# A change to a kernel

A Trainium2 kernel in raw Bass. Each change is traced through the code before it is run; then its result is given, and at the end why.

## The inputs

From the reference program:

~~~python
kernel_name = 'mk_sandwich_d1_jaxref_r2_9c4913'
~~~

The reference program's inputs, by name, type and shape:

~~~text
L0_attn_x: float32 [4, 2048, 512]
L0_attn_Wq: float32 [512, 512]
L0_attn_Wk: float32 [512, 512]
L0_attn_Wv: float32 [512, 512]
L0_attn_Wg: float32 [512, 512]
L0_attn_Wb: float32 [512, 512]
L0_attn_Wa: float32 [16, 512]
L0_attn_dt_bias: float32 [16]
L0_attn_A_log: float32 [16]
L0_attn_norm_w: float32 [32]
L0_attn_Wo: float32 [512, 512]
L0_attn_bo: float32 [512]
L0_ffn_col_emb: float32 [16, 512]
L0_ffn_gate_w1: float32 [512, 256]
L0_ffn_gate_b1: float32 [256]
L0_ffn_gate_w2: float32 [256, 16]
L0_ffn_gate_b2: float32 [16]
L0_ffn_W_cols: float32 [16, 512, 128]
L0_ffn_b_cols: float32 [16, 128]
L0_ffn_proj_w: float32 [2048, 512]
L0_ffn_proj_b: float32 [512]
L0_ffn_ln_g: float32 [512]
L0_ffn_ln_b: float32 [512]
~~~

## The kernel

This version passes the check below. Parts that the changes do not touch are left out, as marked.

~~~python
import math
from contextlib import ExitStack
import concourse.bass as bass
from concourse import mybir
F32 = mybir.dt.float32
I32 = mybir.dt.int32
U32 = mybir.dt.uint32
ALU = mybir.AluOpType
ACT = mybir.ActivationFunctionType
AX = mybir.AxisListType
B, L, D = 4, 2048, 512
H, DH = 16, 32
P = 128
KD = D // P
HP = P // DH
T = 64
NT = L // T
BL = P // T
TB = B // BL
BT = B * T
C = DH
NC = T // C
CS = C // 2
G = KD * B
NP = 5
E, N = 16, 128
HID = 256
ROWS = B * L
XSW = D + 4
SHARE = ROWS + 2 * P
PADROW = E // 2 * SHARE
MQ = 4
NM = -(-(ROWS // P + E - 1) // MQ) * MQ
RSQRT_GUESS = float(0x5f3759df)
NEG = -1.0e30
WID = [CS - 1 - s for s in range(CS - 1)]
PACKS = [(0, 1, 14), (2, 3, 10), (4, 5, 6), (7, 8, 9, 11, 12, 13)]
ORDER = [s for pack in PACKS for s in pack]
OFF = [G * sum(WID[s] for s in ORDER[:ORDER.index(t)]) for t in range(CS - 1)]
NPAIR = G * sum(WID)
GU = G // 2
NW = 3
TURNS = [("pair", 0, 1, i) for i in range(len(PACKS))] + [
# ... lines 44 to 50 left out
BANK = {use: n % NW for n, use in enumerate(TURNS)}
class Chain:
    def __init__(self, eng, sem):
        self.eng, self.sem, self.n = eng, sem, 0
    def __call__(self, ins, behind=0):
        self.n += 1
        ins.then_inc(self.sem, 1)
        self.eng.wait_ge(self.sem, self.n - behind)
    def restart(self):
        self.eng.sem_inc(self.sem, -self.n)
        self.n = 0
def sandwich_kernel(nc, x, w_in, wa, dt_bias, a_log, norm_w, wo, bo, col_emb, gw1, gb1, gw2, gb2,
                    w_cols, b_cols, proj_w, proj_b, ln_g, ln_b,
                    c_sq, c_sel, c_mask, c_iota, c_pad, c_tok, c_row, c_col, out, xs_dram):
    with ExitStack() as ctx:
        def sb(name, shape, dt=F32):
            return ctx.enter_context(nc.sbuf_tensor(name, shape, dt))
        def ps(name, shape):
            return ctx.enter_context(nc.psum_tensor(name, shape, F32))
        def sem(name):
            return ctx.enter_context(nc.semaphore(name))
# ... lines 72 to 105 left out
        eg = sb("eg", [P, G, T])
# ... lines 107 to 116 left out
        A = [sb(f"A{c}", [P, G, 2, C]) for c in range(NC)]
# ... lines 118 to 121 left out
        S = sb("S", [P, G, DH])
        Sd = sb("Sd", [P, G, DH])
        U = sb("U", [P, G, C])
        Ut = sb("Ut", [P, G, CS])
        oT = sb("oT", [P, G, T])
        ctxT = sb("ctxT", [P, G, T])
        y = sb("y", [P, TB, D])
        x1 = sb("x1", [P, TB, D])
        xfw = sb("xfw", [P, TB, XSW])
        ssq = sb("ssq", [P, TB])
        lt = sb("lt", [P, 6, TB, E])
        l1 = sb("l1", [P, 4, TB])
        oh = sb("oh", [P, TB, E])
        base = sb("base", [P, E])
        slotf = sb("slotf", [P, TB])
        slot = sb("slot", [P, TB], I32)
        tok0 = sb("tok0", [P, TB])
        tokf = sb("tokf", [P, TB])
        ctx_flat = ctxT[:].rearrange("p g t -> p (g t)")
        gsb = qsq[1][:], ctx_flat[:, 0:GU * T]
        gT = qraw[1][:], ctx_flat[:, GU * T:2 * GU * T]
        lax = xt[:].rearrange("p b (h e) -> p b h e", h=H)
        xfT = xn[:].rearrange("p b d -> p (b d)").rearrange("p (k t) -> p k t", k=KD)
        hT = ctx_flat[:, 0:HID // P * BT].rearrange("p (n t) -> p n t", n=HID // P)
        junk = y
        osq = [y[:, hp, :] for hp in range(2)]
        ce = qsq[0][0:E, :]
        tabf = A[0][:].rearrange("p g a t -> p (g a t)")[:, 0:6 * P].rearrange("p (n m) -> p n m", n=6)
        vT_flat, beta_flat, eg_flat, dec_flat = (a[:].rearrange("p g t -> p (g t)") for a in (vT, beta, eg, dec))
        kq_flat = kq[:].rearrange("p g c a t -> p (g c a t)")
        sel_flat = sel[:].rearrange("p s l -> p (s l)")
        w_flat = w_sb[:].rearrange("p k n -> p (k n)")
        def side_by_side(flat, at, n, width):
            return [flat[:, at + i * width:at + (i + 1) * width] for i in range(n)]
        wc = [a.rearrange("p (k n) -> p k n", k=KD) for a in side_by_side(w_flat, 0, MQ, D)]
        pw = side_by_side(w_flat, MQ * D, MQ, D)
        pb_sb, lg_sb, lb_sb = side_by_side(w_flat, 2 * MQ * D, 3, D)
        xs = side_by_side(w_flat, (2 * MQ + 3) * D, MQ, XSW)
        pad = w_flat[:, (2 * MQ + 3) * D + MQ * XSW:(2 * MQ + 3) * D + (MQ + 1) * XSW]
        xsb = [a[:, n * D:(n + 1) * D] for a in (vT_flat, beta_flat) for n in range(2)]
        ya = [a[:, n * D:(n + 1) * D] for a in (eg_flat, dec_flat) for n in range(2)]
        z = side_by_side(sel_flat, 0, MQ, D)
        xsT = [a.rearrange("p (k t) -> p k t", k=KD) for a in side_by_side(kq_flat, 0, 2, D)]
        hm = side_by_side(kq_flat, 2 * D, 2, P)
        tb2, tb3 = (a.rearrange("p (e m) -> p e m", e=E) for a in side_by_side(sel_flat, 0, 2, E * P))
        krow = sb("krow", [P, P])
        col = sb("col", [P, 5, E])
        at = 0
        def in_qr(*shape, dt=F32):
            nonlocal at
            n = math.prod(shape)
            a, at = qr[0][:, at:at + n], at + n
            dims = {f"d{i}": d for i, d in enumerate(shape)}
            names = " ".join(dims)
            return a.bitcast(dt).rearrange(f"p ({names}) -> p {names}", **dims)
        tb = in_qr(3, E)
        tab = in_qr(2, P, dt=I32)
        cnt = in_qr(E, dt=I32)
        toki = in_qr(MQ, dt=I32)
        bc = in_qr(MQ)
        wtok = in_qr(MQ, 2)
        mst = in_qr(2, 6)
        ymv = in_qr(MQ, 2)
        yr = in_qr(MQ)
        zmv = in_qr(MQ, 2)
        zr = in_qr(MQ)
        znm = in_qr(MQ)
        work = [ps(f"work{i}", [P, 512]) for i in range(NW)]
        kkq = ps("kkq", [P, G, 2, C])
        uk = ps("uk", [P, G, C])
        uq = ps("uq", [P, G, C])
        su = ps("su", [P, G, DH])
        kkq_flat = kkq[:].rearrange("p g a t -> p (g a t)")
        m_tp = [w[:] for w in work[0:2]]
        m_hp = [a[:].rearrange("p g t -> p (g t)")[:, 0:P] for a in (uk, uq)]
        m_yp = [kkq_flat[:, n * D:(n + 1) * D] for n in range(2)]
        loaded = sem("loaded")
        dve_step, act_step, pool_step = sem("dve_step"), sem("act_step"), sem("pool_step")
        names = """x_loaded xt_free xres_loaded x1_free x1_ready store_done
            x_norm_ready norm_ready xn_ready xT_full xT_ready alpha_full la_e_ready la_l_ready la_ready lax_ready
            G_full g_copied gT_ready diff_ready dec_ready eg_ready
            qk_full q_sq_ready ss_full q_r_ready qraw_free kq_free kq_ready_pe kq_ready_p
            v_full beta_full gate_full vb_ready beta_ready vb_free gate_ready sg_free
            pair_full pr_copied pr_ready pairs_free kkq_full kkq_free A_ready kt_ready kd_ready kqd_ready
            uk_full uq_free corr_full delT_ready S_ready S_ready_p su_full Sd_ready o_full
            o_sq_ready rms_full o_r_ready ctx_raw o_copied ctx_ready wo_full zn_ready y_ready
            xf_ready xfT_full xfT_ready ss_ready hid_full h_ready logits_full lg_ready sig_ready d_ready e_ready
            oh_ready rank_full slot_ready scat_done
            ce_sq ce_n ce_T base_ready setup_v setup_a table_ready
            m_xs_p m_xsb m_t m_t_free m_xsT m_h m_h_free m_hm m_y m_y_free m_v m_r m_n m_free m_t_done m_wfree m_pad
            """.split()
        s = {n: sem(n) for n in names}
        m_add = [sem(f"m_add{pair}") for pair in range(MQ // 2)]
        m_xs, m_wc = ([sem(f"{n}{u}") for u in range(MQ)] for n in ("m_xs", "m_wc"))
        work_free = [sem(f"work{i}_free") for i in range(NW)]
        def bank(*use):
            return work[BANK[use]][:]
        def bank_free(*use):
            return work_free[BANK[use]]
        def unit(a, hp):
            return a[:, hp * GU:(hp + 1) * GU]
        def flat(a):
            return a.rearrange("p g t -> p (g t)")
        def per_chunk(a):
            return a.rearrange("p (g c t) -> p g c t", g=GU, c=NC)
        block = ctx.enter_context(nc.Block())
        x_v = x.rearrange("(bh bl) (i t) d -> bl i t bh d", bl=BL, t=T)
        out_v = out.rearrange("(bh bl) (i t) d -> bl i t bh d", bl=BL, t=T)
        out_rows = out.rearrange("b l d -> (b l) d")
        loads = [
            (squares[:], c_sq), (sel[:], c_sel), (mask[:], c_mask), (iota[:], c_iota), (tok0[:], c_tok), (krow[:], c_row), (col[:], c_col),
            (w_sb[:], w_in.rearrange("(k p) n -> p k n", p=P)),
            (wa_sb[:], wa.rearrange("(k p) n -> p k n", p=P)),
            (dtb[:], dt_bias.partition_broadcast(P)), (neg_a[:], a_log.partition_broadcast(P)),
            (wo_sb[:], wo.rearrange("(k p) n -> p k n", p=P)), (bo_sb[:], bo.partition_broadcast(P)),
            (gw1_sb[:], gw1.rearrange("(k p) n -> p k n", p=P)),
            (gb1_sb[:], gb1),
            (gw2_sb[:], gw2.rearrange("(k p) n -> p k n", p=P)), (gb2_sb[:], gb2.partition_broadcast(P)),
            (ce, col_emb),
        ] + [(nw[DH * h:DH * h + DH, :], norm_w.rearrange("(p o) -> p o", o=1)) for h in range(HP)]
        ALL = 16 * len(loads)
        @block.sync
        def _(sp):
            for dst, src in loads:
                sp.dma_start(dst, src).then_inc(loaded, 16)
            def load_tokens(i):
                sp.wait_ge(s["xt_free"], 1)
                sp.sem_inc(s["xt_free"], -1)
                for bl in range(BL):
                    sp.dma_start(xt[bl * T:(bl + 1) * T], x_v[bl, bass.ds(i, 1)].rearrange("i t b d -> (i t) b d"))\
                        .then_inc(s["x_loaded"], 16)
            def add_and_store(i):
                sp.wait_ge(s["x1_free"], 1)
                sp.sem_inc(s["x1_free"], -1)
                for bl in range(BL):
                    sp.dma_start(x1[bl * T:(bl + 1) * T], x_v[bl, bass.ds(i, 1)].rearrange("i t b d -> (i t) b d"))\
                        .then_inc(s["xres_loaded"], 16)
                sp.wait_ge(s["x1_ready"], 1)
                sp.sem_inc(s["x1_ready"], -1)
                for bl in range(BL):
                    sp.dma_start(out_v[bl, bass.ds(i, 1)].rearrange("i t b d -> (i t) b d"), x1[bl * T:(bl + 1) * T])\
                        .then_inc(s["store_done"], 16)
                sp.wait_ge(s["store_done"], 16 * BL)
                sp.sem_inc(s["store_done"], -(16 * BL))
            load_tokens(0)
            load_tokens(1)
            with sp.Fori(0, NT - 2) as i:
                load_tokens(i + 2)
                add_and_store(i)
            load_tokens(NT - 1)
# ... lines 272 to 275 left out
            for dst, src in ((pad, c_pad), (pb_sb, proj_b.partition_broadcast(P)), (lg_sb, ln_g.partition_broadcast(P)),
                             (lb_sb, ln_b.partition_broadcast(P))):
                sp.dma_start(dst, src).then_inc(s["m_pad"], 16)
            sp.wait_ge(s["m_pad"], 64)
            sp.sem_inc(s["m_pad"], -64)
            for e in range(E):
                behind = nc.sync.value_load(cnt[0:1, e:e + 1], min_val=0, max_val=PADROW)
                sp.dma_start(xs_dram[bass.ds(behind, P)], pad).then_inc(s["m_pad"], 16)
            sp.dma_start(xs_dram[PADROW:PADROW + P], pad).then_inc(s["m_pad"], 16)
            sp.wait_ge(s["m_pad"], 16 * (E + 1))
            sp.sem_inc(s["m_pad"], -(16 * (E + 1)))
            sp.wait_ge(s["scat_done"], 16 * TB * NT)
            with sp.Fori(0, NM // MQ) as q:
                for u in range(MQ):
                    e_m = nc.sync.value_load(tab[0:1, 0, bass.ds(q * MQ + u, 1)], min_val=0, max_val=E - 1)
                    r_m = nc.sync.value_load(tab[0:1, 1, bass.ds(q * MQ + u, 1)], min_val=0, max_val=PADROW)
                    sp.wait_ge(s["m_free"], 1)
                    sp.sem_inc(s["m_free"], -1)
                    sp.wait_ge(s["m_t_done"], 1)
                    sp.sem_inc(s["m_t_done"], -1)
                    sp.dma_start(xs[u], xs_dram[bass.ds(r_m, P)]).then_inc(m_xs[u], 16)
                    sp.wait_ge(s["m_wfree"], 1)
                    sp.sem_inc(s["m_wfree"], -1)
                    sp.dma_start(wc[u], w_cols[bass.ds(e_m, 1)].rearrange("e (k p) n -> p (e k) n", p=P))\
                        .then_inc(m_wc[u], 16)
# ... lines 301 to 304 left out
        def _(pe):
            def into(*use):
                pe.wait_ge(bank_free(*use), 1)
                pe.sem_inc(bank_free(*use), -1)
                return bank(*use)
            def project(name, j, hp, half):
                use = (name, hp if name != "qk" else 2 * j + hp)
                w = bank(*use) if half else into(*use)
                hg = 2 * hp + half
                for f in range(KD):
                    mm = pe.matmul(w[:, half * BT:(half + 1) * BT], w_sb[:, f, j * D + hg * P:j * D + (hg + 1) * P],
                                   xT[:, f, :], start=(f == 0), stop=(f == KD - 1))
                if half:
                    mm.then_inc(s[name + "_full"], 1)
            def squares_sum(n):
                pe.wait_ge(s["q_sq_ready"], 1)
                pe.sem_inc(s["q_sq_ready"], -1)
                w = into("ss", n)
                pe.matmul(w, blk1, qsq[n % 2][:], start=True, stop=True).then_inc(s["ss_full"], 1)
            def turn(name, src, n):
                w = into(name, n)
                for half in range(2):
                    f = 2 * n + half
                    for tb in range(TB):
                        mm = pe.transpose(w[:, half * BT + tb * P:half * BT + (tb + 1) * P], src[:, tb, f * P:(f + 1) * P], ident)
                mm.then_inc(s[name + "_full"], 1)
            def on_tiles(half, full, product):
                for g in range(half * GU, (half + 1) * GU):
                    for h in range(HP):
                        mm = product(g, slice(DH * h, DH * h + DH), slice(DH * h, DH * h + CS))
                if half and full:
                    mm.then_inc(s[full], 1)
            def key_products(c, half):
                if not half:
                    pe.wait_ge(s["kkq_free"], 1)
                    pe.sem_inc(s["kkq_free"], -1)
                on_tiles(half, "kkq_full", lambda g, q, q_half: pe.matmul(
                    kkq[q, g], kq[q, g, c, 0, :], kq[q, g, c].rearrange("p a t -> p (a t)"), start=True, stop=True))
            def spread_pairs(c, j, i):
                w = into("pair", c, j, i)
                o = 0
                for t0 in PACKS[i]:
                    n = G * WID[t0]
                    mm = pe.matmul(w[:, o:o + n], sel[:, j * CS + t0, :], A[c][:, :, 0, j * CS + t0 + 1:(j + 1) * CS],
                                   start=(o == 0), stop=True, skip_group_check=True)
                    o += n
                mm.then_inc(s["pair_full"], 1)
            def state_to_u(c, half):
                if not half:
                    pe.wait_ge(s["kqd_ready"], 1)
                    pe.sem_inc(s["kqd_ready"], -1)
                    pe.wait_ge(s["S_ready"], 1)
                    pe.sem_inc(s["S_ready"], -1)
                on_tiles(half, "uk_full", lambda g, q, q_half: pe.matmul(
                    uk[q, g], S[q, g, :], kqd[c][q, g, 0, :], start=(g == 0), stop=True, skip_group_check=True))
            def first_half_to_u(c, half):
                if not half:
                    pe.wait_ge(s["delT_ready"], 1)
                    pe.sem_inc(s["delT_ready"], -1)
                on_tiles(half, "corr_full", lambda g, q, q_half: pe.matmul(
                    uk[q, g, CS:C], delT[c][q_half, g, :], A[c][q_half, g, 0, CS:C],
                    start=False, stop=True, skip_group_check=True))
            def state_to_outputs(c, half):
                if not half:
                    pe.wait_ge(s["uq_free"], 1)
                    pe.sem_inc(s["uq_free"], -1)
                on_tiles(half, None, lambda g, q, q_half: pe.matmul(
                    uq[q, g], S[q, g, :], kqd[c][q, g, 1, :], start=(g == 0), stop=True, skip_group_check=True))
            def chunk_to_outputs(c, half):
                on_tiles(half, "o_full", lambda g, q, q_half: pe.matmul(
                    uq[q, g], delT[c][q, g, :], A[c][q, g, 1, :], start=False, stop=True, skip_group_check=True))
            def change_state(c, half):
                if not half:
                    pe.wait_ge(s["delT_ready"], 1)
                    pe.sem_inc(s["delT_ready"], -1)
                    pe.wait_ge(s["kd_ready"], 1)
                    pe.sem_inc(s["kd_ready"], -1)
                on_tiles(half, "su_full", lambda g, q, q_half: pe.matmul(
                    su[q, g, :], kd[c][q, g, :], delT[c][q, g, :], start=True, stop=True))
            def log_alpha(tb):
                w = bank("alpha") if tb else into("alpha")
                for f in range(KD):
                    mm = pe.matmul(w[:, tb * H:(tb + 1) * H], xT[:, f, tb * P:(tb + 1) * P], wa_sb[:, f, :],
                                   start=(f == 0), stop=(f == KD - 1))
                if tb == TB - 1:
                    mm.then_inc(s["alpha_full"], 1)
# ... lines 391 to 399 left out
            def outputs_squares_sum(hp):
                pe.wait_ge(s["o_sq_ready"], 1)
                pe.sem_inc(s["o_sq_ready"], -1)
                w = into("rms", hp)
                pe.matmul(w, blk1, osq[hp], start=True, stop=True).then_inc(s["rms_full"], 1)
            def output_projection(tb):
                w = into("wo", tb)
                for hg in range(KD):
                    mm = pe.matmul(w, flat(ctxT[:, hg * B + tb * BL:hg * B + (tb + 1) * BL, :]), wo_sb[:, hg, :],
                                   start=(hg == 0), stop=(hg == KD - 1))
                mm.then_inc(s["wo_full"], 1)
            def gate_hidden():
                w = into("hid")
                for n in range(HID // P):
                    for f in range(KD):
                        mm = pe.matmul(w[:, n * BT:(n + 1) * BT], gw1_sb[:, f, n * P:(n + 1) * P], xfT[:, f, :],
                                       start=(f == 0), stop=(f == KD - 1))
                mm.then_inc(s["hid_full"], 1)
# ... lines 418 to 602 left out
            with pe.Fori(0, NM // MQ):
                def turn_rows(u):
                    pe.wait_ge(m_xs[u], 16)
                    pe.sem_inc(m_xs[u], -16)
                    pe.sem_inc(s["m_xs_p"], 1)
                    pe.wait_ge(s["m_t_free"], 1)
                    pe.sem_inc(s["m_t_free"], -1)
                    for f in range(KD):
                        mm = pe.transpose(m_tp[u % 2][:, f * P:(f + 1) * P], xs[u][:, f * P:(f + 1) * P], ident)
                    mm.then_inc(s["m_t"], 1)
                def neurons(u):
                    pe.wait_ge(m_wc[u], 48)
                    pe.sem_inc(m_wc[u], -48)
                    pe.wait_ge(s["m_xsT"], 1)
                    pe.sem_inc(s["m_xsT"], -1)
                    pe.wait_ge(s["m_h_free"], 1)
                    pe.sem_inc(s["m_h_free"], -1)
                    for f in range(KD):
                        mm = pe.matmul(m_hp[u % 2], wc[u][:, f, :], xsT[u % 2][:, f, :],
                                       start=(f == 0), stop=(f == KD - 1))
                    mm.then_inc(s["m_h"], 1)
                def columns_result(u):
                    pe.wait_ge(s["m_hm"], 1)
                    pe.sem_inc(s["m_hm"], -1)
                    pe.wait_ge(s["m_y_free"], 1)
                    pe.sem_inc(s["m_y_free"], -1)
                    pe.matmul(m_yp[u % 2], hm[u % 2], pw[u], start=True, stop=True).then_inc(s["m_y"], 1)
                for stage, u in ((turn_rows, 0), (turn_rows, 1), (neurons, 0), (neurons, 1), (turn_rows, 2), (columns_result, 0),
                                 (turn_rows, 3), (columns_result, 1), (neurons, 2), (neurons, 3), (columns_result, 2),
# ... lines 632 to 634 left out
        def _(act):
            link = Chain(act, act_step)
            def load_ln_exp():
                nc.scalar.preload_act_table_set("natural_log_exp_and_others")
            def norm_tokens(dst, src, r, nm, ready):
                for tb in range(TB):
                    link(nc.scalar.activation(dst[:, tb, 0:D], src[:, tb, :], ACT.Identity,
                                              scale=r[:, tb:tb + 1], bias=nm[:, tb:tb + 1]))
                    act.sem_inc(ready, 1)
# ... lines 644 to 653 left out
            def copy_outputs(c):
                act.wait_ge(s["o_full"], 1)
                act.sem_inc(s["o_full"], -1)
                link(nc.scalar.activation(oT[:, :, c * C:(c + 1) * C], uq[:], ACT.Copy))
                act.sem_inc(s["uq_free"], 1)
            def copy_turned(name, dst, ready, n):
                act.wait_ge(s[name + "_full"], 1)
                act.sem_inc(s[name + "_full"], -1)
                link(nc.scalar.activation(dst[:, 2 * n:2 * n + 2, :].rearrange("p k t -> p (k t)"), bank(name, n), ACT.Copy))
                act.sem_inc(bank_free(name, n), 1)
                act.sem_inc(ready, 1)
# ... lines 665 to 673 left out
            def inverse_norm(n):
                r = qr[n % 2][:]
                act.wait_ge(s["ss_full"], 1)
                act.sem_inc(s["ss_full"], -1)
                link(nc.scalar.activation(r, bank("ss", n), ACT.Ln))
                act.sem_inc(bank_free("ss", n), 1)
                nc.scalar.activation(r, r, ACT.Exp, scale=-0.5, **({"bias": lnq[:]} if n < 2 else {}))\
                    .then_inc(s["q_r_ready"], 1)
# ... lines 682 to 691 left out
            def pair_decays(hp):
                act.wait_ge(s["diff_ready"], 1)
                act.sem_inc(s["diff_ready"], -1)
                link(nc.scalar.activation(flat(unit(dec, hp)), flat(unit(dec, hp)), ACT.Exp))
                act.sem_inc(s["dec_ready"], 1)
            def square_outputs(hp):
                nc.scalar.activation(osq[hp], flat(unit(oT, hp)), ACT.Square).then_inc(s["o_sq_ready"], 1)
            def inverse_rms(hp):
                r = qr[hp][:]
                act.wait_ge(s["rms_full"], 1)
                act.sem_inc(s["rms_full"], -1)
                link(nc.scalar.activation(r, bank("rms", hp), ACT.Ln, scale=1.0 / DH, bias=eps6[:]))
                act.sem_inc(bank_free("rms", hp), 1)
                nc.scalar.activation(r, r, ACT.Exp, scale=-0.5).then_inc(s["o_r_ready"], 1)
            def sigmoid(name, hp, dst):
                act.wait_ge(s[name + "_full"], 1)
                act.sem_inc(s[name + "_full"], -1)
                return nc.scalar.activation(dst, bank(name, hp), ACT.Sigmoid)
            def copy_values(hp):
                act.wait_ge(s["v_full"], 1)
                act.sem_inc(s["v_full"], -1)
                link(nc.scalar.activation(flat(unit(vT, hp)), bank("v", hp), ACT.Copy))
                act.sem_inc(bank_free("v", hp), 1)
# ... lines 715 to 766 left out
                def next_gate(hp):
                    act.wait_ge(s["sg_free"], 1)
                    act.sem_inc(s["sg_free"], -1)
                    link(sigmoid("gate", hp, sg[:]))
                    act.sem_inc(s["gate_ready"], 1)
# ... lines 772 to 776 left out
                    norm_tokens(xfw, x1, rstd, nmr, s["xf_ready"])
                    act.sem_inc(s["x1_free"], 1)
                    for tb in range(TB):
                        link(nc.scalar.activation(junk[:, tb, :], xfw[:, tb, 0:D], ACT.Square, accum_out=ssq[:, tb:tb + 1]))
                    act.sem_inc(s["ss_ready"], 1)
                if ahead:
                    next_gate(1)
                def next_beta(hp):
                    link(sigmoid("beta", hp, flat(unit(beta, hp))))
                    act.sem_inc(bank_free("beta", hp), 1)
                    act.sem_inc(s["beta_ready"], 1)
                if ahead:
                    if chain:
                        act.wait_ge(s["vb_free"], 1)
                        act.sem_inc(s["vb_free"], -1)
                    next_beta(0)
                if after:
                    copy_turned("xfT", xfT, s["xfT_ready"], 0)
                    copy_turned("xfT", xfT, s["xfT_ready"], 1)
                if ahead:
                    next_beta(1)
                if after:
                    act.wait_ge(s["hid_full"], 1)
                    act.sem_inc(s["hid_full"], -1)
                    for n in range(HID // P):
                        link(nc.scalar.activation(hT[:, n, :], bank("hid")[:, n * BT:(n + 1) * BT], ACT.Gelu, bias=gb1_sb[:, n:n + 1]))
                    act.sem_inc(bank_free("hid"), 1)
                    act.sem_inc(s["h_ready"], 1)
                if ahead:
                    copy_pairs(0, 0)
                    copy_values(0)
                if after:
                    act.wait_ge(s["lg_ready"], 1)
                    act.sem_inc(s["lg_ready"], -1)
                    nc.scalar.activation(lt[:, 1], lt[:, 1], ACT.Tanh, scale=0.5).then_inc(s["sig_ready"], 1)
                load_ln_exp()
                if ahead:
                    copy_values(1)
                    act.sem_inc(s["vb_ready"], 1)
                if after:
                    act.wait_ge(s["d_ready"], 1)
                    act.sem_inc(s["d_ready"], -1)
                    nc.scalar.activation(lt[:, 3], lt[:, 2], ACT.Exp).then_inc(s["e_ready"], 1)
                link.restart()
            act.wait_ge(loaded, ALL)
            load_ln_exp()
            act.wait_ge(s["setup_v"], 1)
            act.sem_inc(s["setup_v"], -1)
            link(nc.scalar.activation(neg_a[:], neg_a[:], ACT.Exp))
            act.sem_inc(s["setup_a"], 1)
            link(nc.scalar.activation(junk[0:E, 0, :], ce, ACT.Square, accum_out=ce_s[:, 0:1]))
            act.sem_inc(s["ce_sq"], 1)
            link.restart()
            step(1, False, False, True)
            step(0, True, False, True)
            with act.Fori(0, NT // 2 - 1):
                step(1, True, True, True)
                step(0, True, True, True)
            step(1, True, True, False)
            step(0, False, True, False)
            with act.Fori(0, NM // MQ):
                def copy_turned_rows(u):
                    act.wait_ge(s["m_t"], 1)
                    act.sem_inc(s["m_t"], -1)
                    act.sem_inc(s["m_t_done"], 1)
                    link(nc.scalar.activation(xsT[u % 2].rearrange("p k t -> p (k t)"), m_tp[u % 2], ACT.Copy))
                    act.sem_inc(s["m_t_free"], 1)
                    act.sem_inc(s["m_xsT"], 1)
                def activate(u):
                    act.wait_ge(s["m_h"], 1)
                    act.sem_inc(s["m_h"], -1)
                    link(nc.scalar.activation(hm[u % 2], m_hp[u % 2], ACT.Gelu, bias=bc[:, u:u + 1]))
                    act.sem_inc(s["m_h_free"], 1)
                    act.sem_inc(s["m_hm"], 1)
                for stage, u in ((copy_turned_rows, 0), (copy_turned_rows, 1), (activate, 0), (activate, 1),
                                 (copy_turned_rows, 2), (copy_turned_rows, 3), (activate, 2), (activate, 3)):
                    stage(u)
                link.restart()
        @block.gpsimd
        def _(pool):
            link = Chain(pool, pool_step)
            def decay_state(p, c):
                pool.wait_ge(s["S_ready_p"], 1)
                pool.sem_inc(s["S_ready_p"], -1)
                nc.gpsimd.tensor_tensor(Sd[:], S[:], eg_end[p][:, :, c:c + 1].to_broadcast([P, G, DH]), ALU.mult)\
                    .then_inc(s["Sd_ready"], 1)
            def decay_k_and_q(c):
                link(nc.gpsimd.tensor_tensor(kqd[c][:], kq[:, :, c], eg[:, :, c * C:(c + 1) * C].unsqueeze(2).to_broadcast([P, G, 2, C]),
                                             ALU.mult))
                pool.sem_inc(s["kqd_ready"], 1)
            def pairs_times_beta(c, j):
                pool.wait_ge(s["pr_copied"], 1)
                pool.sem_inc(s["pr_copied"], -1)
                for t0 in range(CS - 1):
                    a = pairs[j][:, OFF[t0]:OFF[t0] + G * WID[t0]].rearrange("p (g t) -> p g t", g=G)
                    t = c * C + j * CS + t0 + 1
                    ins = nc.gpsimd.tensor_tensor(a, a, beta[:, :, t:t + WID[t0]], ALU.mult)
                ins.then_inc(s["pr_ready"], 1)
            def step(p, chain, after, ahead, added):
                if chain:
                    decay_state(p, 0)
                    decay_k_and_q(1)
                    pool.sem_inc(s["kq_free"], 1)
                    pairs_times_beta(0, 1)
                    pool.wait_ge(s["kt_ready"], 1)
                    pool.sem_inc(s["kt_ready"], -1)
                    for c in range(NC):
                        link(nc.gpsimd.tensor_tensor(kd[c][:], kd[c][:], dec[:, :, c * C + C - 1:c * C + C].to_broadcast([P, G, C]),
                                                     ALU.mult))
                        pool.sem_inc(s["kd_ready"], 1)
                if ahead:
                    pool.wait_ge(s["la_ready"], 1)
                    pool.sem_inc(s["la_ready"], -1)
                    nc.gpsimd.tensor_copy(lax, la[:].unsqueeze(3).to_broadcast([P, TB, H, DH])).then_inc(s["lax_ready"], 1)
                if after:
                    for hp in range(2):
                        pool.wait_ge(s["o_copied"], 1)
                        pool.sem_inc(s["o_copied"], -1)
                        nc.gpsimd.tensor_tensor(unit(ctxT, hp), unit(ctxT, hp), unit(silu[1 - p], hp), ALU.mult)\
                            .then_inc(s["ctx_ready"], 1)
                if chain:
                    pairs_times_beta(1, 0)
                if after:
                    pool.wait_ge(s["xres_loaded"], 16 * BL)
                    pool.sem_inc(s["xres_loaded"], -(16 * BL))
                    for tb in range(TB):
                        pool.wait_ge(s["zn_ready"], 1)
                        pool.sem_inc(s["zn_ready"], -1)
                        link(nc.gpsimd.tensor_tensor(x1[:, tb, :], x1[:, tb, :], y[:, tb, :], ALU.add))
                    pool.sem_inc(s["y_ready"], 1)
                    pool.sem_inc(s["x1_ready"], 1)
                if ahead:
                    for hp in range(2):
                        pool.wait_ge(s["gT_ready"], 1)
                        pool.sem_inc(s["gT_ready"], -1)
                        d = flat(unit(dec, hp))
                        link(nc.gpsimd.tensor_tensor(d, gsb[hp], gT[hp], ALU.subtract))
                        dt = d.rearrange("p (n t) -> p n t", t=C)
                        link(nc.gpsimd.tensor_tensor(dt, dt, mask[:].unsqueeze(1).to_broadcast([P, GU * NC, C]), ALU.add))
                        pool.sem_inc(s["diff_ready"], 1)
                if chain:
                    decay_state(p, 1)
                    pairs_times_beta(1, 1)
                if ahead:
                    pool.wait_ge(s["eg_ready"], 2)
                    pool.sem_inc(s["eg_ready"], -2)
                    pool.wait_ge(s["kq_ready_p"], 4)
                    pool.sem_inc(s["kq_ready_p"], -4)
                    decay_k_and_q(0)
                    pool.wait_ge(s["beta_ready"], 2)
                    pool.sem_inc(s["beta_ready"], -2)
                    pairs_times_beta(0, 0)
                if after:
                    pool.wait_ge(s["slot_ready"], 1)
                    pool.sem_inc(s["slot_ready"], -1)
                    for tb in range(TB):
                        nc.gpsimd.indirect_dma_start(
                            xs_dram, bass.IndirectOffsetOnAxis(ap=slot[:, tb:tb + 1].bitcast(U32), axis=0),
                            xfw[:, tb, :], None).then_inc(s["scat_done"], 16)
                    pool.wait_ge(s["scat_done"], added)
                link.restart()
            pool.wait_ge(loaded, ALL)
            link(nc.gpsimd.memset(minus_half[:], -0.5))
            link(nc.gpsimd.memset(S[:], 0.0))
            pool.sem_inc(s["S_ready"], 1)
            link(nc.gpsimd.memset(base[:], 0.0))
            pool.sem_inc(s["base_ready"], 1)
            for n in ("xt_free", "x1_free", "kkq_free", "uq_free", "sg_free", "S_ready_p"):
                pool.sem_inc(s[n], 1)
            for f in work_free:
                pool.sem_inc(f, 1)
            for n in ("pairs_free", "qraw_free"):
                pool.sem_inc(s[n], 2)
            link.restart()
            ROW = 16 * TB
            step(1, False, False, True, None)
            step(0, True, False, True, None)
            with pool.Fori(0, NT // 2 - 1) as i:
                step(1, True, True, True, i * (2 * ROW) + ROW)
                step(0, True, True, True, i * (2 * ROW) + 2 * ROW)
            step(1, True, True, False, (NT - 1) * ROW)
            step(0, False, True, False, NT * ROW)
            def add_bias(u):
                pool.wait_ge(s["m_xs_p"], 1)
                pool.sem_inc(s["m_xs_p"], -1)
                link(nc.gpsimd.tensor_copy(wtok[:, u, :], xs[u][:, D:D + 2]))
                link(nc.gpsimd.tensor_tensor(xsb[u], xs[u][:, 0:D], pb_sb, ALU.add))
                pool.sem_inc(s["m_xsb"], 1)
                pool.sem_inc(s["m_free"], 1)
            def inverse_std(r, mv, pair, added=None):
                two = slice(2 * pair, 2 * pair + 2)
                link(nc.gpsimd.tensor_scalar(r[:, two], mv[:, two, 1], 1e-5, None, ALU.add))
                if added is not None:
                    pool.wait_ge(m_add[pair], added)
                link(nc.gpsimd.tensor_tensor(r[:, two], r[:, two], minus_half[:].to_broadcast([P, 2]), ALU.pow))
            def four_tiles(last, added):
                for pair in range(MQ // 2):
                    pool.wait_ge(s["m_v"], 1)
                    pool.sem_inc(s["m_v"], -1)
                    inverse_std(yr, ymv, pair)
                    pool.sem_inc(s["m_r"], 1)
                for pair in range(MQ // 2):
                    tiles = (2 * pair, 2 * pair + 1)
                    pool.wait_ge(s["m_n"], 1)
                    pool.sem_inc(s["m_n"], -1)
                    inverse_std(zr, zmv, pair, added)
                    two = slice(2 * pair, 2 * pair + 2)
                    link(nc.gpsimd.tensor_scalar(znm[:, two], zmv[:, two, 0], -1.0, None, ALU.mult))
                    link(nc.gpsimd.tensor_tensor(znm[:, two], znm[:, two], zr[:, two], ALU.mult))
                    link(nc.gpsimd.tensor_copy(toki[:, tiles[0]:tiles[1] + 1], wtok[:, tiles[0]:tiles[1] + 1, 1]))
                    for u in tiles:
                        link(nc.gpsimd.tensor_scalar(z[u], ya[u], zr[:, u:u + 1], znm[:, u:u + 1], ALU.mult, ALU.add))
                        nc.gpsimd.indirect_dma_start(
                            out_rows, bass.IndirectOffsetOnAxis(ap=toki[:, u:u + 1].bitcast(U32), axis=0), z[u], None,
                            bounds_check=ROWS - 1, oob_is_err=False, compute_op=ALU.add).then_inc(m_add[pair], 16)
                    if not last:
                        for u in tiles:
                            add_bias(u)
                link.restart()
            for u in range(MQ):
                add_bias(u)
            four_tiles(False, None)
            with pool.Fori(0, NM // MQ - 2) as q:
                four_tiles(False, q * 32 + 32)
            four_tiles(True, (NM // MQ - 1) * 32)
            for pair in range(MQ // 2):
                pool.wait_ge(m_add[pair], NM // MQ * 32)
        @block.vector
        def _(dve):
            link = Chain(dve, dve_step)
            v = nc.vector
            turns = (slice(0, G // 2), slice(G // 2, G))
            def rsqrt(r, var, t):
                link(v.tensor_scalar(r.bitcast(I32), var.bitcast(I32), -0.5, RSQRT_GUESS, ALU.mult, ALU.add))
                for _ in range(3):
                    link(v.tensor_tensor(t, r, r, ALU.mult))
                    link(v.scalar_tensor_tensor(t, t, -0.5, var, ALU.mult, ALU.mult))
                    link(v.scalar_tensor_tensor(r, t, 1.5, r, ALU.add, ALU.mult))
            def token_stats(src, tb):
                link(v.bn_stats(stats[:, tb, :], src[:, tb, :]))
                link(v.bn_aggr(mv[:, tb, :], stats[:, tb, :]))
            def token_norm(r, nm, ready):
                link(v.tensor_scalar(ve[:], mv[:, :, 1], 1e-5, None, ALU.add))
                rsqrt(r[:], ve[:], nt1[:])
                link(v.scalar_tensor_tensor(nm[:], mv[:, :, 0], -1.0, r[:], ALU.mult, ALU.mult))
                dve.sem_inc(ready, 1)
            def next_tokens_norm():
                dve.wait_ge(s["x_loaded"], 16 * BL)
                dve.sem_inc(s["x_loaded"], -(16 * BL))
                for tb in range(TB):
                    token_stats(xt, tb)
                token_norm(x_rstd, x_nmr, s["x_norm_ready"])
            def decay_products(c):
                dve.wait_ge(s["kkq_full"], 1)
                dve.sem_inc(s["kkq_full"], -1)
                link(v.tensor_tensor(A[c][:], kkq[:], dec[:, :, c * C:(c + 1) * C].unsqueeze(2).to_broadcast([P, G, 2, C]), ALU.mult))
                dve.sem_inc(s["kkq_free"], 1)
                dve.sem_inc(s["A_ready"], 1)
            def solve_half(c, j):
                h = slice(j * CS, (j + 1) * CS)
                th = slice(c * C + j * CS, c * C + (j + 1) * CS)
                for g in turns:
                    link(v.tensor_tensor(Ut[:, g], vT[:, g, th], uk[:, g, h], ALU.subtract), behind=1)
                for g in turns:
                    link(v.tensor_tensor(U[:, g, h], Ut[:, g], beta[:, g, th], ALU.mult), behind=1)
                dve.wait_ge(s["pr_ready"], 1)
                dve.sem_inc(s["pr_ready"], -1)
                if (c, j) == (NC - 1, 1):
                    dve.wait_ge(dve_step, link.n)
                    dve.sem_inc(s["vb_free"], 1)
                for t0 in range(CS - 1):
                    n, at = WID[t0], j * CS + t0
                    pr = pairs[j][:, OFF[t0]:OFF[t0] + G * n].rearrange("p (g t) -> p g t", g=G)
                    for g in turns:
                        link(v.tensor_tensor(Ut[:, g, 0:n], pr[:, g], U[:, g, at:at + 1].to_broadcast([P, G // 2, n]),
                                             ALU.mult), behind=1)
                    for g in turns:
                        link(v.tensor_tensor(U[:, g, at + 1:at + 1 + n], U[:, g, at + 1:at + 1 + n], Ut[:, g, 0:n],
# ... lines 1055 to 1059 left out
            def add_to_state():
                dve.wait_ge(s["su_full"], 1)
                dve.sem_inc(s["su_full"], -1)
                dve.wait_ge(s["Sd_ready"], 1)
                dve.sem_inc(s["Sd_ready"], -1)
                link(v.tensor_tensor(S[:], Sd[:], su[:], ALU.add))
                dve.sem_inc(s["S_ready"], 1)
                dve.sem_inc(s["S_ready_p"], 1)
            def scale(n):
                j, hp = divmod(n, 2)
                dve.wait_ge(s["q_r_ready"], 1)
                dve.sem_inc(s["q_r_ready"], -1)
                link(v.tensor_tensor(unit(kq, hp)[:, :, :, 1 - j, :], per_chunk(qraw[n % 2][:]), per_chunk(qr[n % 2][:]), ALU.mult))
                dve.sem_inc(s["qraw_free"], 1)
                dve.sem_inc(s["kq_ready_pe"], 1)
                dve.sem_inc(s["kq_ready_p"], 1)
# ... lines 1076 to 1084 left out
            def log_alpha():
                dve.wait_ge(s["la_l_ready"], 1)
                dve.sem_inc(s["la_l_ready"], -1)
                link(v.scalar_tensor_tensor(alog[:, 1, :], alog[:, 0, :], 0.0, alog[:, 3, :], ALU.max, ALU.add))
                link(v.tensor_tensor(la[:], alog[:, 1, :].rearrange("p (b h) -> p b h", b=TB),
                                     neg_a[:].unsqueeze(1).to_broadcast([P, TB, H]), ALU.mult))
                dve.sem_inc(s["la_ready"], 1)
            def normed_outputs(hp):
                dve.wait_ge(s["o_r_ready"], 1)
                dve.sem_inc(s["o_r_ready"], -1)
                link(v.scalar_tensor_tensor(flat(unit(ctxT, hp)), flat(unit(oT, hp)), nw[:], qr[hp][:], ALU.mult, ALU.mult))
                dve.sem_inc(s["ctx_raw"], 1)
                dve.sem_inc(s["o_copied"], 1)
# ... lines 1098 to 1211 left out
                if after:
                    dve.wait_ge(s["ss_ready"], 1)
                    dve.sem_inc(s["ss_ready"], -1)
                    link(v.tensor_scalar(ve[:], ssq[:], 1e-24, None, ALU.max))
                    rsqrt(rstd[:], ve[:], nt1[:])
                    choose_columns()
                    rows_of_tokens()
                if chain:
                    add_to_state()
                link.restart()
            dve.wait_ge(loaded, ALL)
            link(v.memset(U[:], 0.0))
            link(v.memset(eps6[:], 1e-6))
            link(v.memset(lnq[:], -0.5 * math.log(DH)))
            dve.sem_inc(s["setup_v"], 1)
            dve.wait_ge(s["setup_a"], 1)
            dve.sem_inc(s["setup_a"], -1)
            link(v.tensor_scalar(neg_a[:], neg_a[:], -1.0, None, ALU.mult))
            dve.wait_ge(s["ce_sq"], 1)
            dve.sem_inc(s["ce_sq"], -1)
            link(v.tensor_scalar(ce_s[:, 1:2], ce_s[:, 0:1], 1e-24, None, ALU.max))
            rsqrt(ce_s[:, 2:3], ce_s[:, 1:2], ce_s[:, 3:4])
            link(v.tensor_scalar(ce, ce, ce_s[:, 2:3], None, ALU.mult))
            dve.sem_inc(s["ce_n"], 1)
            dve.wait_ge(s["ce_T"], 1)
            dve.sem_inc(s["ce_T"], -1)
            link(v.tensor_copy(ceT[:].rearrange("p k e -> p (k e)"), work[0][:, 0:KD * E]))
            dve.wait_ge(s["base_ready"], 1)
            dve.sem_inc(s["base_ready"], -1)
            link(v.tensor_copy(tokf[:], tok0[:]))
            next_tokens_norm()
            link.restart()
            step(1, False, False, True)
            step(0, True, False, True)
            with dve.Fori(0, NT // 2 - 1):
                step(1, True, True, True)
                step(0, True, True, True)
            step(1, True, True, False)
            step(0, False, True, False)
            link(v.tensor_tensor(tb[:, 2, :], base[:], col[:, 1, :], ALU.mult))
            link(v.tensor_tensor(cnt, tb[:, 2, :], col[:, 2, :], ALU.add))
            link(v.tensor_scalar(tabf[:, 0, :], krow[:], float(P), None, ALU.mult))
            link(v.tensor_tensor(tb2[:], base[:].unsqueeze(2).to_broadcast([P, E, P]),
                                 tabf[:, 0, :].unsqueeze(1).to_broadcast([P, E, P]), ALU.is_gt))
            link(v.tensor_reduce(tb[:, 0, :], tb2[:], AX.X, ALU.add))
            link(v.tensor_copy(tb[:, 1, :], tb[:, 0, :]))
            for e in range(1, E):
                link(v.tensor_tensor(tb[:, 1, e:e + 1], tb[:, 1, e:e + 1], tb[:, 1, e - 1:e], ALU.add))
            link(v.tensor_tensor(tb2[:], tb[:, 1, :].unsqueeze(2).to_broadcast([P, E, P]),
                                 krow[:].unsqueeze(1).to_broadcast([P, E, P]), ALU.is_le))
            link(v.tensor_reduce(tabf[:, 1, :], tb2[:].rearrange("p e m -> p m e"), AX.X, ALU.add))
            for n, step in ((2, tb[:, 0, :]), (3, col[:, 3, :]), (4, col[:, 4, :])):
                link(v.tensor_tensor(tb3[:], tb2[:], step.unsqueeze(2).to_broadcast([P, E, P]), ALU.mult))
                link(v.tensor_reduce(tabf[:, n, :], tb3[:].rearrange("p e m -> p m e"), AX.X, ALU.add))
            link(v.tensor_tensor(tabf[:, 2, :], krow[:], tabf[:, 2, :], ALU.subtract))
            link(v.tensor_scalar(tabf[:, 4, :], tabf[:, 4, :], 1.0, float(P), ALU.add, ALU.mult))
            link(v.tensor_tensor(tabf[:, 4, :], tabf[:, 4, :], tabf[:, 2, :], ALU.mult))
            link(v.tensor_tensor(tab[:, 1, :], tabf[:, 3, :], tabf[:, 4, :], ALU.add))
            link(v.tensor_scalar(tab[:, 0, :], tabf[:, 1, :], float(E - 1), None, ALU.min))
            dve.sem_inc(s["table_ready"], 1)
            for n, free in (("m_free", MQ), ("m_t_done", MQ), ("m_wfree", MQ), ("m_t_free", 2), ("m_h_free", 2), ("m_y_free", 2)):
                dve.sem_inc(s[n], free)
            link.restart()
            with dve.Fori(0, NM // MQ):
                def row_stats(mv, u):
                    link(v.bn_stats(mst[:, u % 2], ya[u]))
                    link(v.bn_aggr(mv[:, u], mst[:, u % 2]))
                for pair in range(MQ // 2):
                    for u in (2 * pair, 2 * pair + 1):
                        dve.wait_ge(s["m_xsb"], 1)
                        dve.sem_inc(s["m_xsb"], -1)
                        dve.wait_ge(s["m_y"], 1)
                        dve.sem_inc(s["m_y"], -1)
                        dve.sem_inc(s["m_wfree"], 1)
                        link(v.scalar_tensor_tensor(ya[u], m_yp[u % 2], wtok[:, u, 0:1], xsb[u], ALU.mult, ALU.add))
                        dve.sem_inc(s["m_y_free"], 1)
                        row_stats(ymv, u)
                    dve.sem_inc(s["m_v"], 1)
                for pair in range(MQ // 2):
                    dve.wait_ge(s["m_r"], 1)
                    dve.sem_inc(s["m_r"], -1)
                    for u in (2 * pair, 2 * pair + 1):
                        link(v.scalar_tensor_tensor(ya[u], ya[u], ymv[:, u, 0:1], lg_sb, ALU.subtract, ALU.mult))
                        link(v.scalar_tensor_tensor(ya[u], ya[u], yr[:, u:u + 1], lb_sb, ALU.mult, ALU.add))
                        row_stats(zmv, u)
                    dve.sem_inc(s["m_n"], 1)
                link.restart()
def column_rows():
    import numpy as np
    e = np.arange(E)
    front, sign = e // 2 * SHARE, 1 - 2 * (e % 2)
    first = np.where(e % 2, front + SHARE - 1, front)
    behind = np.where(e % 2, first + 1 - P, first)
    return np.stack([first, sign, behind, np.diff(behind, append=PADROW), np.diff(sign, append=0)])
def constants():
    import numpy as np
    p = np.arange(P)
    same = (p[:, None] // DH) == (p[None, :] // DH)
    squares = np.stack([np.eye(P), same, same & (p[:, None] <= p[None, :]), p[:, None] < p[None, :],
                        np.ones((P, P))], axis=1)
    sel = same[:, None, :] & ((p % DH)[:, None] == np.arange(C)[None, :])[:, :, None]
    mask = np.where(np.arange(C)[None, :] >= (p % DH)[:, None], 0.0, NEG)
    iota = np.broadcast_to(np.arange(E), (P, E))
    pad = np.zeros((P, XSW))
    pad[:, D + 1] = 2 * ROWS
    tok = (np.arange(TB)[None, :] * BL + p[:, None] // T) * L + p[:, None] % T
    row = np.broadcast_to(p, (P, P))
    col = np.broadcast_to(column_rows(), (P, 5, E))
    return {n: np.ascontiguousarray(a, dtype=np.float32) for n, a in
            dict(c_sq=squares, c_sel=sel, c_mask=mask, c_iota=iota, c_pad=pad, c_tok=tok, c_row=row, c_col=col).items()}
def kernel(**inputs):
    import numpy as np
    import concourse.bacc as bacc
    from concourse.bass_utils import run_bass_kernel_spmd as run
    a = {n[3:]: np.asarray(v) for n, v in inputs.items()}
    laid = {
        "x": a["attn_x"],
        "w_in": np.concatenate([a[f"attn_W{n}"].T for n in "qkvbg"], axis=1),
        "wa": a["attn_Wa"].T, "dt_bias": a["attn_dt_bias"], "a_log": a["attn_A_log"], "norm_w": a["attn_norm_w"],
        "wo": a["attn_Wo"].T, "bo": a["attn_bo"], "col_emb": a["ffn_col_emb"],
        "gw1": a["ffn_gate_w1"], "gb1": a["ffn_gate_b1"].reshape(HID // P, P).T, "gw2": a["ffn_gate_w2"], "gb2": a["ffn_gate_b2"],
        "w_cols": a["ffn_W_cols"], "b_cols": a["ffn_b_cols"][:, :, None], "proj_w": a["ffn_proj_w"].reshape(E, N, D),
        "proj_b": a["ffn_proj_b"], "ln_g": a["ffn_ln_g"], "ln_b": a["ffn_ln_b"], **constants(),
    }
    nc = bacc.Bacc("TRN2", target_bir_lowering=False, num_devices=1)
    arrays, args = {}, {}
    for name, v in laid.items():
        arrays[f"in_{name}"] = v = np.ascontiguousarray(v)
        args[name] = nc.dram_tensor(f"in_{name}", v.shape, mybir.dt.from_np(v.dtype), kind="ExternalInput").ap()
    out = nc.dram_tensor("out", (B, L, D), F32, kind="ExternalOutput").ap()
    xs_dram = nc.dram_tensor("xs_rows", (PADROW + P, XSW), F32, kind="Internal").ap()
    sandwich_kernel(nc, out=out, xs_dram=xs_dram, **args)
    return run(nc, [arrays], core_ids=[0]).results[0]["out"]
~~~

## The check

Each version is built for the chip and then run in the instruction-level simulator with its race detector on. The run must end, and the outputs must be finite and agree with the reference within bounds. A version can fail by a data race, a semaphore race, a deadlock, NaN or inf, wrong values, a read of memory that it has not written, or a refusal by the build. The simulator fills memory that was never written with NaN and refuses most reads of bytes that still belong to an earlier tile. The race detector takes semaphore waits and drains, with what follows from them, as order. Queue order serves between TensorE's matmuls and transposes, except in the row-tile case below; on another engine it does not order a compute instruction's write after an earlier compute instruction's read, whatever the distance. It also counts as data races, when nothing orders them, two engines on one PSUM bank and 32-partition quadrant, reads included; two matmuls from different row tiles of one tiling mode into one bank and quadrant; and two Pool instructions in which different Q7 cores both read or both write the same 16 partitions, the cores being counted from each operand's start partition. A wait on an engine's compute instruction covers its earlier compute instructions. Most reads of SBUF or PSUM bytes last written under another tensor's name are refused, padding included.

## Change 1, to the kernel above

~~~diff
--- before.py
+++ after.py
@@ -180,6 +180,7 @@
         toki = in_qr(MQ, dt=I32)
         bc = in_qr(MQ)
         wtok = in_qr(MQ, 2)
+        token = in_qr(MQ)
         mst = in_qr(2, 6)
         ymv = in_qr(MQ, 2)
         yr = in_qr(MQ)
@@ -834,6 +835,7 @@
                 step(0, True, True, True)
             step(1, True, True, False)
             step(0, False, True, False)
+            nc.scalar.preload_act_table_set("gelu_and_others")
             with act.Fori(0, NM // MQ):
                 def copy_turned_rows(u):
                     act.wait_ge(s["m_t"], 1)
@@ -975,6 +977,10 @@
                     pool.sem_inc(s["m_v"], -1)
                     inverse_std(yr, ymv, pair)
                     pool.sem_inc(s["m_r"], 1)
+                link(nc.gpsimd.tensor_copy(token[:], wtok[:, :, 1]))
+                if not last:
+                    for u in range(MQ):
+                        add_bias(u)
                 for pair in range(MQ // 2):
                     tiles = (2 * pair, 2 * pair + 1)
                     pool.wait_ge(s["m_n"], 1)
@@ -983,15 +989,12 @@
                     two = slice(2 * pair, 2 * pair + 2)
                     link(nc.gpsimd.tensor_scalar(znm[:, two], zmv[:, two, 0], -1.0, None, ALU.mult))
                     link(nc.gpsimd.tensor_tensor(znm[:, two], znm[:, two], zr[:, two], ALU.mult))
-                    link(nc.gpsimd.tensor_copy(toki[:, tiles[0]:tiles[1] + 1], wtok[:, tiles[0]:tiles[1] + 1, 1]))
+                    link(nc.gpsimd.tensor_copy(toki[:, tiles[0]:tiles[1] + 1], token[:, tiles[0]:tiles[1] + 1]))
                     for u in tiles:
                         link(nc.gpsimd.tensor_scalar(z[u], ya[u], zr[:, u:u + 1], znm[:, u:u + 1], ALU.mult, ALU.add))
                         nc.gpsimd.indirect_dma_start(
                             out_rows, bass.IndirectOffsetOnAxis(ap=toki[:, u:u + 1].bitcast(U32), axis=0), z[u], None,
                             bounds_check=ROWS - 1, oob_is_err=False, compute_op=ALU.add).then_inc(m_add[pair], 16)
-                    if not last:
-                        for u in tiles:
-                            add_bias(u)
                 link.restart()
             for u in range(MQ):
                 add_bias(u)
~~~

### Trace

1. The hunks, in order.
 - `token = in_qr(MQ)` adds 4 fp32 columns to the `qr[0]` carve-up and shifts `mst` through `znm` by 4.
 - `nc.scalar.preload_act_table_set("gelu_and_others")` is added on ACT before its last loop.
 - In `four_tiles`, a copy of `wtok[:, :, 1]` into `token` is added after the `m_r` loop. The four `add_bias(u)` calls, which touch `m_xs_p`, `wtok`, `xsb`, `m_xsb` and `m_free`, now follow it.
 - `toki` is copied from `token` instead of `wtok`.
 - The per-pair `add_bias` calls after the scatters are removed.

2. Does the carve-up still fit? `qr[n % 2]` receives a whole `bank("ss", n)`, which is 512 columns. The running sum is 48, 304, 320, 324, 328, 336, then `token` to 340, `mst` 352, `ymv` 360, `yr` 364, `zmv` 372, `zr` 376, `znm` 380. 380 is below 512, and these are all views of the one tensor `qr[0]`.

3. Is `token` written before it is read, with the right rows? `link(nc.gpsimd.tensor_copy(token[:], wtok[:, :, 1]))` waits for its own completion through `Chain`. It precedes `add_bias`, which overwrites `wtok`. The next round's write follows linked `toki` copies. All of this is SBUF work on partition-aligned operands, and `toki` still names the current round's tokens.

4. May `wtok` and `xsb` be overwritten this early? Their readers are the DVE instructions `scalar_tensor_tensor(ya[u], m_yp[u % 2], wtok[:, u, 0:1], xsb[u], ...)`. Each is linked, and `m_v` rises after two of them. Pool has taken both `m_v` counts before the moved calls, so all four reads are complete.

5. Can the early `add_bias` stall for ever? In round 0 it needs four `m_xs_p` from PE's round 1.
 - SP has four `m_free` from the calls before `four_tiles`. It has `m_t_done` from ACT's round 0, and four `m_wfree` that DVE gives before the second `m_v`.
 - PE's round 1 reaches `turn_rows(3)` after `columns_result(0)`. That needs one `m_y_free`, and two stand free after DVE's first half of round 0.
 - `m_hm` comes from ACT, which does not wait on Pool here.
 The four signals therefore arrive. On the last round `last` skips the calls, so the counts balance too.

6. What did the removed position also order? Formerly `add_bias(0)` and `add_bias(1)` ran after the linked `z[0]` and `z[1]`, both of which read `ya`. `pool.sem_inc(s["m_xsb"], 1)` thus told DVE that Pool was done with that pair's `ya`. Now, in round 0, Pool raises `m_xsb` four times before it takes any `m_n`.

7. DVE by hand, rounds 0 to 1.
 - In round 0's second loop it takes both `m_r`, already given, rewrites `ya[0..3]` and raises `m_n` twice.
 - In round 1 with u = 0 it waits for `m_xsb` (already available), then for `m_y`, and issues the write to `ya[0]`.
 - Meanwhile Pool takes the first `m_n`, runs `inverse_std`, two `znm` operations and the `toki` copy, and only then reads `ya[0]` in `tensor_scalar(z[u], ya[u], zr..., znm...)`.

8. Does another path hold back that write? `m_y` comes from `columns_result(0)`, which waits for `m_hm` and `m_y_free`. `m_hm` follows `m_h`, which follows `m_wc`, `m_xsT` and `m_h_free`. `m_y_free` and `m_wfree` are DVE's own signals. The `m_free` that SP consumed for round 1 dates from before `four_tiles`. None follows the round-0 `z` reads. DVE's next `m_r` wait comes after the first-half writes of round 1. The Trainium skill's overview says engines run in parallel and synchronize only through semaphores, so the Pool read and the DVE write are unordered. The same holds for `ya[1]` to `ya[3]`; a middle round q against q + 1 repeats it.

9. Are the other second-half buffers exposed? `zmv` is rewritten only after the next `m_r`, which Pool issues after finishing the previous round. `z` is guarded as before by `m_add[pair]` inside `inverse_std`, and `yr` by the `m_n` waits. Only `ya` lost its guard.

10. The ACT preload: the later `Gelu` uses that set, and the Trainium skill's ScalarE page lists copy as filler in every set. No memory is touched.

11. Weighing: no hang, space or first-read fault appears. The lost write-after-read order on `ya` is structural from the first pair of rounds. Early overwriting could also spoil values, but the race detector should report the unordered Pool read and DVE write first. The forecast is a data race on `ya`.

Verdict before the run: it fails with a data race (chance of passing: 4 in 100).

### Result

The version failed with a data race.

~~~text
RaceCondition: Single-core race (core 0)
READ(eg) without proper synchronization with prior op WRITE(eg) which is DVE instruction #11713, but this READ is only synchronized with DVE instructions through #11704.
Prior Instruction I-11140 : DVE TensorScalarPtr out=[dt.float32@eg_set:[[1024, 128], [1, 512]]] in=[dt.float32@kkq_set:[[1024, 128], [1, 512]], dt.float32@qr0_set+328:[[512, 128], [1, 1]], dt.float32@vT_set:[[1024, 128], [1, 512]]] op0=AluOpType.mult reverse0=False op1=AluOpType.add reverse1=False apply_transpose=False is_tensor_scalar_addr=False is_scalar_tensor_tensor=True is_tensor_tensor_scan=False negate_second_output=False  update:S[dve_step]++1
Current Instruction I-7310 :  PL TensorScalarPtr wait:S[pool_step]>=26 out=[dt.float32@sel_set:[[4096, 128], [1, 512]]] in=[dt.float32@eg_set:[[1024, 128], [1, 512]], dt.float32@qr0_set+372:[[512, 128], [1, 1]], dt.float32@qr0_set+376:[[512, 128], [1, 1]]] op0=AluOpType.mult reverse0=False op1=AluOpType.add reverse1=False apply_transpose=False is_tensor_scalar_addr=False is_scalar_tensor_tensor=False is_tensor_tensor_scan=False negate_second_output=False  update:S[pool_step]++1
~~~

## Trying a fix

Steps 6 to 8 name this fault: DVE #11713 (I-11140) rewrites `ya[0]`, the first 512 columns of `eg`, while Pool I-7310 still reads it for `z[0]`, synchronized only through #11704. `m_xsb` must follow `z`; holding back that signal alone keeps `add_bias` early.

~~~diff
--- before.py
+++ after.py
@@ -964,5 +964,4 @@
                 link(nc.gpsimd.tensor_copy(wtok[:, u, :], xs[u][:, D:D + 2]))
                 link(nc.gpsimd.tensor_tensor(xsb[u], xs[u][:, 0:D], pb_sb, ALU.add))
-                pool.sem_inc(s["m_xsb"], 1)
                 pool.sem_inc(s["m_free"], 1)
             def inverse_std(r, mv, pair, added=None):
@@ -996,7 +995,10 @@
                             out_rows, bass.IndirectOffsetOnAxis(ap=toki[:, u:u + 1].bitcast(U32), axis=0), z[u], None,
                             bounds_check=ROWS - 1, oob_is_err=False, compute_op=ALU.add).then_inc(m_add[pair], 16)
+                        if not last:
+                            pool.sem_inc(s["m_xsb"], 1)
                 link.restart()
             for u in range(MQ):
                 add_bias(u)
+                pool.sem_inc(s["m_xsb"], 1)
             four_tiles(False, None)
             with pool.Fori(0, NM // MQ - 2) as q:
~~~

Each later `m_xsb` now follows the completed `z[u]` read, and all four next `xsb` and `wtok` writes precede it. Four starting signals and four per non-last round match DVE's waits. `m_free` still comes early, so PE's next `turn_rows` is not held, and DVE's second half needs no `m_xsb`; no cycle appears. A fault hidden behind the first, perhaps in left-out lines, is the remaining risk, and a small one. Chance of passing: 90 in 100.

The patched version passed the check.

The run confirms that `m_xsb` raised after the linked `z[u]` read closes the race, so the patch cures the fault; the patched version was not run on a chip. The early copies and `m_free` stay. `m_wfree` still stands behind the `m_xsb` wait, so SP's weight loads for round 2 again wait for `z[u]` of round 0, as they did before the change. The try's "so PE's next `turn_rows` is not held" goes too far: the early `m_free` of round 0 serves the row loads of round 2, and while round 1's `turn_rows` are not held, those of round 2 follow `columns_result(2)` of round 1, whose `m_y_free` DVE raises only after the `m_xsb` behind `z[0]`. No hunk was tested alone.

## Why change 1 failed

Engines synchronize only through semaphores, and unsynced access to the same memory is a real hazard, as the Trainium skill's overview states. Before the change, `add_bias(u)` stood after the linked `z` reads, so one signal carried two promises: its inputs were full and `ya` was free. Moved ahead of `m_n`, it kept only the first. A chip could scatter a later round's values; not run.

The trace in hindsight. The forecast was right. Steps 6 and 8 decided it, and both hold: step 6 named the order that the old place of `add_bias` had carried, and step 8 found no other path from the round-0 `z` reads to the next write. The offsets in the message agree with step 2: `wtok` starts at 328, `zr` at 372 and `znm` at 376. The result shows step 7's pair, `ya[0]` in round 0 against round 1. The patched version bears out steps 5 and 9 in the simulator: the early `add_bias` calls do not hang it, and no signal besides `m_xsb` had to be moved. In step 5, part of SP's loop is left out.

To carry over. When a call that raises a semaphore is moved earlier past reads on its own engine, list every buffer whose reuse that semaphore guarded, not only the one it fills, and trace whether the other engine's next write still waits for those reads.
